# Expert phase: weight-ready and output-ready semaphores renumbered from one, with the separate first-expert semaphore folded in

A Trainium2 kernel in raw Bass, reviewed for correctness before it was run.

## The reference

~~~python
import numpy as np
import jax
import jax.numpy as jnp
def _softmax(x, axis=-1):
    return jax.nn.softmax(x, axis=axis)
def _gelu(x):
    return jax.nn.gelu(x, approximate=True)
def _silu(x):
    return jax.nn.silu(x)
def _sigmoid(x):
    return jax.nn.sigmoid(x)
def _layernorm(x, axis=-1, eps=1e-05):
    m = jnp.mean(x, axis=axis, keepdims=True)
    v = jnp.var(x, axis=axis, keepdims=True)
    return (x - m) / jnp.sqrt(v + eps)
def _scatter_add(tgt, idx, src, axis=0):
    return tgt.at[idx].add(src)
def _segment_sum(src, seg, n):
    return jax.ops.segment_sum(src, seg, n)
kernel_name = 'mk_xattn_ffn_d1_seqx_r4_12dc73'
def setup_inputs(seed: int=0):
    np.random.seed(seed)
    _w = jnp.asarray
    def _rec_inputs():
        import jax
        import jax.numpy as jnp
        _rk = jax.random.key(seed)
        x = 7.22e-05 + 1 * jax.random.normal(jax.random.fold_in(_rk, 1), (32, 128, 256), jnp.float32)
        _lenS = 128 - jax.random.randint(jax.random.fold_in(_rk, 7), (32,), 0, max(1, 128 // 4) + 1, jnp.int32)
        _lenS2 = 128 - jax.random.randint(jax.random.fold_in(_rk, 8), (32,), 0, max(1, 128 // 4) + 1, jnp.int32)
        _ctx_768P = jax.random.normal(jax.random.fold_in(_rk, 11), (32, 16, 192), jnp.float32)
        _ctx_768c = jax.random.dirichlet(jax.random.fold_in(_rk, 511), 0.3 * jnp.ones((16,), jnp.float32), (32, 128))
        _ctx_768t = jnp.einsum('bsk,bkd->bsd', _ctx_768c, _ctx_768P)
        _ctx_768t = _ctx_768t * jax.lax.rsqrt(jnp.mean(jnp.square(_ctx_768t)) + 1e-12) * 0.953939
        ctx_768 = 2.09791e-05 + 1.00001 * (_ctx_768t + 0.3 * jax.random.normal(jax.random.fold_in(_rk, 611), (32, 128, 192), jnp.float32))
        return (x, ctx_768)
    x, ctx_768 = _rec_inputs()
    def _L0_xattn_setup():
        import jax, jax.numpy as jnp
        import numpy as np
        HEADS = 16
        DIM_HEAD = 64
        key = jax.random.key(seed)
        ks = jax.random.split(key, 7)
        B, Nq, Dq = (4, 512, 256)
        Nk, Dc = (256, 192)
        inner = HEADS * DIM_HEAD
        sq = 1.0 / np.sqrt(Dq)
        sc = 1.0 / np.sqrt(Dc)
        si = 1.0 / np.sqrt(inner)
        return {'x': jax.random.normal(ks[0], (B, Nq, Dq), dtype=jnp.float32), 'context': jax.random.normal(ks[1], (B, Nk, Dc), dtype=jnp.float32), 'Wq': jax.random.normal(ks[2], (Dq, inner), dtype=jnp.float32) * sq, 'Wk': jax.random.normal(ks[3], (Dc, inner), dtype=jnp.float32) * sc, 'Wv': jax.random.normal(ks[4], (Dc, inner), dtype=jnp.float32) * sc, 'Wo': jax.random.normal(ks[5], (inner, Dq), dtype=jnp.float32) * si, 'bo': jax.random.normal(ks[6], (Dq,), dtype=jnp.float32) * 0.01}
    _L0_xattn_all = _L0_xattn_setup()
    _L0_xattn_in = {k: v for k, v in _L0_xattn_all.items() if k in ('Wq', 'Wk', 'Wv', 'Wo', 'bo')}
    del _L0_xattn_all
    def _L0_ffn_setup():
        import jax, jax.numpy as jnp
        import numpy as np
        D = 256
        H = 1024
        E = 8
        B = 2
        T = 512
        LN_EPS = 1e-05
        def _layer_norm(r, gamma, beta):
            mu = jnp.mean(r, axis=-1, keepdims=True)
            var = jnp.mean(jnp.square(r - mu), axis=-1, keepdims=True)
            return (r - mu) * jax.lax.rsqrt(var + LN_EPS) * gamma + beta
        key = jax.random.key(seed)
        ks = jax.random.split(key, 9)
        s_in = 1.0 / np.sqrt(D)
        s_hid = 1.0 / np.sqrt(H)
        x = jax.random.normal(ks[0], (B, T, D), dtype=jnp.float32)
        Wg = jax.random.uniform(ks[1], (D, E), jnp.float32, -s_in, s_in)
        bg = jax.random.uniform(ks[2], (E,), jnp.float32, -s_in, s_in)
        W1 = jax.random.uniform(ks[3], (E, D, H), jnp.float32, -s_in, s_in)
        b1 = jax.random.uniform(ks[4], (E, H), jnp.float32, -s_in, s_in)
        W2 = jax.random.uniform(ks[5], (E, H, D), jnp.float32, -s_hid, s_hid)
        b2 = jax.random.uniform(ks[6], (E, D), jnp.float32, -s_hid, s_hid)
        gamma = jnp.ones((D,), jnp.float32)
        beta = jnp.zeros((D,), jnp.float32)
        return {'x': x, 'Wg': Wg, 'bg': bg, 'W1': W1, 'b1': b1, 'W2': W2, 'b2': b2, 'gamma': gamma, 'beta': beta}
    _L0_ffn_all = _L0_ffn_setup()
    _L0_ffn_in = {k: v for k, v in _L0_ffn_all.items() if k in ('Wg', 'bg', 'W1', 'b1', 'W2', 'b2', 'gamma', 'beta')}
    del _L0_ffn_all
    return {'x': x, 'ctx_768': ctx_768, 'L0_xattn_Wq': _L0_xattn_in['Wq'], 'L0_xattn_Wk': _L0_xattn_in['Wk'], 'L0_xattn_Wv': _L0_xattn_in['Wv'], 'L0_xattn_Wo': _L0_xattn_in['Wo'], 'L0_xattn_bo': _L0_xattn_in['bo'], 'L0_ffn_Wg': _L0_ffn_in['Wg'], 'L0_ffn_bg': _L0_ffn_in['bg'], 'L0_ffn_W1': _L0_ffn_in['W1'], 'L0_ffn_b1': _L0_ffn_in['b1'], 'L0_ffn_W2': _L0_ffn_in['W2'], 'L0_ffn_b2': _L0_ffn_in['b2'], 'L0_ffn_gamma': _L0_ffn_in['gamma'], 'L0_ffn_beta': _L0_ffn_in['beta']}
def reference(x, ctx_768, L0_xattn_Wq, L0_xattn_Wk, L0_xattn_Wv, L0_xattn_Wo, L0_xattn_bo, L0_ffn_Wg, L0_ffn_bg, L0_ffn_W1, L0_ffn_b1, L0_ffn_W2, L0_ffn_b2, L0_ffn_gamma, L0_ffn_beta):
    import jax
    import jax.numpy as jnp
    def _L0_xattn_ref(x, context, Wq, Wk, Wv, Wo, bo):
        import jax, jax.numpy as jnp
        import numpy as np
        HEADS = 16
        DIM_HEAD = 64
        B, Nq, _ = x.shape
        Nk = context.shape[1]
        h, dh = (HEADS, DIM_HEAD)
        q = (x @ Wq).reshape(B, Nq, h, dh)
        k = (context @ Wk).reshape(B, Nk, h, dh)
        v = (context @ Wv).reshape(B, Nk, h, dh)
        scale = 1.0 / jnp.sqrt(jnp.asarray(dh, dtype=x.dtype))
        scores = jnp.einsum('bqhd,bkhd->bhqk', q, k) * scale
        attn = jax.nn.softmax(scores, axis=-1)
        out = jnp.einsum('bhqk,bkhd->bqhd', attn, v).reshape(B, Nq, h * dh)
        return out @ Wo + bo
    def _L0_ffn_ref(x, Wg, bg, W1, b1, W2, b2, gamma, beta):
        import jax, jax.numpy as jnp
        import numpy as np
        D = 256
        H = 1024
        E = 8
        B = 2
        T = 512
        LN_EPS = 1e-05
        def _layer_norm(r, gamma, beta):
            mu = jnp.mean(r, axis=-1, keepdims=True)
            var = jnp.mean(jnp.square(r - mu), axis=-1, keepdims=True)
            return (r - mu) * jax.lax.rsqrt(var + LN_EPS) * gamma + beta
        logits = jnp.einsum('btd,de->bte', x, Wg) + bg
        top2_vals, top2_idx = jax.lax.top_k(logits, 2)
        scores = jax.nn.softmax(top2_vals, axis=-1)
        onehot = jax.nn.one_hot(top2_idx, E, dtype=x.dtype)
        combine = jnp.einsum('btk,btke->bte', scores, onehot)
        h = jnp.einsum('btd,edh->bteh', x, W1) + b1[None, None]
        h = jax.nn.gelu(h, approximate=False)
        y = jnp.einsum('bteh,ehd->bted', h, W2) + b2[None, None]
        out = jnp.einsum('bted,bte->btd', y, combine)
        return _layer_norm(x + out, gamma, beta)
    x = x + _L0_xattn_ref(_layernorm(x, axis=-1), ctx_768, L0_xattn_Wq, L0_xattn_Wk, L0_xattn_Wv, L0_xattn_Wo, L0_xattn_bo)
    x = x + _L0_ffn_ref(_layernorm(x, axis=-1), L0_ffn_Wg, L0_ffn_bg, L0_ffn_W1, L0_ffn_b1, L0_ffn_W2, L0_ffn_b2, L0_ffn_gamma, L0_ffn_beta)
    return x
_drawn_inputs = setup_inputs
def setup_inputs(seed=0):
    import zlib
    import numpy as np
    out = dict(_drawn_inputs(seed))
    spreads = {'L0_ffn_gamma': (1.0, 0.2), 'L0_ffn_beta': (0.0, 0.1)}
    factors = {'L0_xattn_bo': 5.381, 'L0_ffn_bg': 4.153, 'L0_ffn_b1': 8.0, 'L0_ffn_b2': 8.0}
    for name, (base, spread) in spreads.items():
        noise = np.random.default_rng([zlib.crc32(name.encode()), seed]).standard_normal(out[name].shape)
        drawn = base * np.exp(spread * noise) if base else spread * noise
        out[name] = jnp.asarray(drawn.astype(out[name].dtype))
    for name, factor in factors.items():
        out[name] = (out[name] * factor).astype(out[name].dtype)
    return out
~~~

## The kernel before

This version passed the check below.

Parts that the change does not touch are left out, as marked.

~~~python
from contextlib import ExitStack
import concourse.bass as bass
from concourse import mybir
F32 = mybir.dt.float32
F32R = mybir.dt.float32r
BF16 = mybir.dt.bfloat16
I32 = mybir.dt.int32
U32 = mybir.dt.uint32
ALU = mybir.AluOpType
ACT = mybir.ActivationFunctionType
AX_X = mybir.AxisListType.X
P = 128
B, D, DC = 32, 256, 192
HEADS, DH = 16, 64
INNER = HEADS * DH
GB = 4
GT = GB * P
NG = B // GB
NM = INNER // P
KD = D // P
E, H = 8, 1024
KH = H // P
REGION = B * P + P
SLOTS = (2 * B * P + E * (P - 1)) // P + 1
RING = 2
WIDE = KD * H
TILE_BITS = 7
assert KD * H == KH * D and 1 << TILE_BITS == P
EPS = 1e-5
CELLS = 16
RSQRT_SEED = 0x5F3759DF
# ... lines 32 to 41 left out
ROUTING_STEPS = {0: ["z0", "z1"], 2: ["logits"], 4: ["rank"]}
FIRST, LATER, LAST = pair_bank_order(False), pair_bank_order(True), ["z0", "z1", "logits", "rank"]
# ... lines 44 to 54 left out
def build(nc, x, ctx_in, Wq, Wk, Wv, Wo, bo, Wg, bg, W1, b1, W2, b2, gamma, beta, out):
    x2_dram = nc.dram_tensor("x2_dram", (B * P, D), F32).ap()
    z_dram = nc.dram_tensor("z_dram", (B * P, D), F32).ap()
    routed_in = nc.dram_tensor("routed_in", (E * REGION + P, D), F32).ap()
    routed_out = nc.dram_tensor("routed_out", (SLOTS * P, D), F32).ap()
    with ExitStack() as whole:
        def keep(name, shape, dt):
            return whole.enter_context(nc.sbuf_tensor(name, shape, dt))
# ... lines 63 to 71 left out
        combine(nc, x2_dram, z_dram, routed_out, gamma, beta, places_all, weights_all, cells, out)
def carry(eng, cell):
    return eng.tensor_tensor(cell[:, 0:1], cell[:, 1:2], cell[:, 1:2], ALU.add)
class Links:
    def __init__(self, eng, sem, before=0):
        self.eng, self.sem, self.before, self.n = eng, sem, before, 0
    def __call__(self, ins):
        self.n += 1
        ins.then_inc(self.sem, 1)
        self.eng.wait_ge(self.sem, self.before + self.n)
def rsqrt_and_shift(nc, link, mv, t, rstd, shift):
    v, a = t[:, 0:GB], t[:, GB:2 * GB]
# ... lines 84 to 95 left out
def attention(nc, x, ctx_in, Wq, Wk, Wv, Wo, bo, Wg, bg, x2_dram, z_dram, routed_in,
              ident, places_all, weights_all, chosen_sum, ones_b, cells):
    with ExitStack() as ctx:
        def sb(name, shape, dt=F32):
            return ctx.enter_context(nc.sbuf_tensor(name, shape, dt))
        def psum(name, shape):
            return ctx.enter_context(nc.psum_tensor(name, shape, F32))
        def sem(name):
            return ctx.enter_context(nc.semaphore(name))
# ... lines 105 to 163 left out
        block = ctx.enter_context(nc.Block())
        def take(eng, name, g):
            b, n = pair_bank(name, g)
            if not (isinstance(n, int) and n == 0):
                eng.wait_ge(free[b], n)
            return b
        def filled(eng, name, g):
            b, n = pair_bank(name, g)
            eng.wait_ge(full[b], n + 1)
            return b
        def drained(eng, name, g, taken=None):
            b, n = pair_bank(name, g)
            if b != taken:
                eng.wait_ge(free[b], n + 1)
        @block.sync
        def _(sp):
            def load_x(g):
                sp.dma_start(xin[:, :, :], x[bass.ds(g * GB, GB), :, :].rearrange("b p d -> p b d")).then_inc(x_in, 16)
            def load_c(g):
                src = ctx_in[bass.ds(g * GB, GB), :, :]
# ... lines 184 to 187 left out
            with sp.Fori(1, NG) as g:
# ... lines 189 to 193 left out
                sp.wait_ge(x2_ready, GB * g)
                sp.dma_start(x2_dram[bass.ds(row, GT), :].rearrange("(b p) d -> p b d", p=P), x2[:, :, :]).then_inc(x2_stored, 16)
                sp.wait_ge(z_ready, g)
                sp.dma_start(z_dram[bass.ds(row, GT), :].rearrange("(b p) d -> p b d", p=P), z[:, :, :]).then_inc(z_stored, 16)
            sp.wait_ge(x2_ready, GB * NG)
            last = (NG - 1) * GT
# ... lines 200 to 205 left out
        def _(pool):
# ... lines 207 to 222 left out
            def group(g):
# ... lines 224 to 231 left out
                pool.tensor_tensor(x_bo[:, :, :], xin[:, :, :], bo_all[:, :].unsqueeze(1).to_broadcast([P, GB, D]),
                                   ALU.add).then_inc(x_used, 1)
            def normalise_out(g):
                pool.wait_ge(norm2_ready, g)
# ... lines 236 to 242 left out
            def scatter(g, picks):
# ... lines 244 to 246 left out
                for b, k in picks:
                    pool.indirect_dma_start(
                        out=routed_in, out_offset=bass.IndirectOffsetOnAxis(ap=places[:, b, k:k + 1], axis=0),
                        in_=z[:, b, :], in_offset=None).then_inc(scattered, 16)
            def steps(g):
                for m in range(NM):
# ... lines 253 to 271 left out
        def _(act):
            def halves(n):
                return stage[:, n % 2, 0:INNER], stage[:, n % 2, INNER:2 * INNER]
            act.dma_start(stage[:, 0, 0:INNER], Wv[0:P, :]).then_inc(w_in[0], 16)
            act.dma_start(stage[0:DH, 0, INNER:], Wv[P:DC, :]).then_inc(w_in[0], 16)
            act.dma_start(stage[DH:P, 0, INNER:], Wv[P:DC, :]).then_inc(w_in[0], 16)
            act.dma_start(stage[:, 1, 0:INNER], Wk[0:P, :]).then_inc(w_in[1], 16)
            act.dma_start(stage[0:DH, 1, INNER:], Wk[P:DC, :]).then_inc(w_in[1], 16)
            act.dma_start(stage[DH:P, 1, INNER:], Wk[P:DC, :]).then_inc(w_in[1], 16)
            act.dma_start(bo_all[:, :], bo.rearrange("(a n) -> a n", a=1).to_broadcast([P, D])).then_inc(small_in, 16)
            act.dma_start(bg_all[:, :], bg.rearrange("(a n) -> a n", a=1).to_broadcast([P, E])).then_inc(small_in, 16)
            act.dma_start(wg[:, :, :], Wg.rearrange("(k p) e -> p k e", p=P)).then_inc(small_in, 16)
            for n, (hi, end) in enumerate(((wv_hi, wv_end), (wk_hi, wk_end))):
                act.wait_ge(w_in[n], 48)
                nc.scalar.activation(hi[:, :], halves(n)[0], ACT.Copy).then_inc(w_hi, 1)
                nc.scalar.activation(end[:, :], halves(n)[1], ACT.Copy).then_inc(w_hi, 1)
            act.wait_ge(w_ready, 1)
            act.dma_start(stage[:, 0, :].rearrange("p (k n) -> p k n", k=KD), Wq.rearrange("(k p) n -> p k n", p=P)).then_inc(w_in[2], 16)
            act.wait_ge(w_ready, 2)
            act.dma_start(stage[:, 1, :].rearrange("p (k n) -> p k n", k=NM), Wo.rearrange("(k p) n -> p k n", p=P)).then_inc(w_in[3], 16)
            act.wait_ge(w_in[2], 16)
            nc.scalar.activation(wq_hi[:, :, :].rearrange("p k n -> p (k n)"), stage[:, 0, :], ACT.Copy).then_inc(w_hi, 1)
            act.wait_ge(w_in[3], 16)
            nc.scalar.activation(wo_hi[:, :, :].rearrange("p k n -> p (k n)"), stage[:, 1, :], ACT.Copy).then_inc(w_hi, 1)
            def queries_keys(g, m):
                if not (is_first(g) and m < 2):
# ... lines 298 to 302 left out
            def group(g):
                gate = not is_first(g)
                for k, hi in enumerate((cT_hi, cT_end_hi)):
                    b = filled(act, f"c{k}", g)
                    nc.scalar.activation(hi[:, :], pair[:, b, :], ACT.Copy).then_inc(cT_hi_ready, 1)
                for j in range(2 * GB):
                    b = filled(act, f"v{j}", g)
# ... lines 310 to 353 left out
        def _(dve):
            for n, (lo, hi, end) in enumerate(((wv_lo, wv_hi, wv_end), (wk_lo, wk_hi, wk_end))):
                dve.wait_ge(w_hi, 2 * n + 2)
                nc.vector.tensor_tensor(lo[:, :], stage[:, n, 0:INNER], hi[:, :].bitcast(F32), ALU.subtract)
                nc.vector.tensor_tensor(end[DH:P, :], stage[DH:P, n, INNER:], end[DH:P, :].bitcast(F32), ALU.subtract).then_inc(w_ready, 1)
            def late_weights():
                dve.wait_ge(w_hi, 5)
                nc.vector.tensor_tensor(wq_lo[:, :, :].rearrange("p k n -> p (k n)"), stage[:, 0, :],
                                        wq_hi[:, :, :].rearrange("p k n -> p (k n)").bitcast(F32), ALU.subtract).then_inc(w_ready, 1)
                dve.wait_ge(w_hi, 6)
                nc.vector.tensor_tensor(wo_lo[:, :, :].rearrange("p k n -> p (k n)"), stage[:, 1, :],
                                        wo_hi[:, :, :].rearrange("p k n -> p (k n)").bitcast(F32), ALU.subtract).then_inc(w_ready, 1)
            def statistics(link, src):
                for b in range(GB):
# ... lines 368 to 390 left out
            def group(g, link):
# ... lines 392 to 410 left out
                for m in range(NM):
# ... lines 412 to 415 left out
                    for a in range(2):
                        link(nc.vector.tensor_reduce(row_max[:, a, :], s_ps[:, m % 2, a, :, :], AX_X, ALU.max))
                        nc.vector.tensor_tensor(probs[:, m % 2, a, :, :], s_ps[:, m % 2, a, :, :],
                                                row_max[:, a, :].unsqueeze(2).to_broadcast([P, GB, P]), ALU.subtract).then_inc(shifted, 1)
                        if a == 0 and m >= 2:
                            outputs_lo(g, m - 2)
# ... lines 422 to 434 left out
                for b in range(GB):
                    dve.wait_ge(y_full, GB * g + b + 1)
                    nc.vector.tensor_tensor(x2[:, b, :], y_ps[:, b, 0:D], x_bo[:, b, :], ALU.add).then_inc(x2_ready, 1)
            def routing(g, m, link):
                if m == 2:
# ... lines 440 to 447 left out
                    link(i)
                    nc.vector.tensor_tensor(gap[:, :], best[:, :, 1], best[:, :, 0], ALU.subtract).then_inc(gap_ready, 1)
                    for t in range(GB):
                        i = nc.vector.max_index(best_at[:, t, :], best[:, t, :], logits[:, t, :])
# ... lines 452 to 492 left out
        def _(pe):
# ... lines 494 to 543 left out
            def project_out(g, t, ms):
                rows = slice(t * P, t * P + P)
                if 0 in ms:
                    pe.wait_ge(shifted, g * (2 * NM) + (2 * NM - 2 if t < 2 else 2 * NM))
                for m in ms:
                    if (t, m) in ((0, NM - 4), (0, NM - 3), (2, NM - 2), (0, NM - 1)):
# ... lines 550 to 641 left out
LINKS_PER_GROUP = 75
def experts(nc, W1, b1, W2, b2, routed_in, routed_out, ident, places_all, chosen_sum, ones_b, cells):
    with ExitStack() as ctx:
        def sb(name, shape, dt=F32):
            return ctx.enter_context(nc.sbuf_tensor(name, shape, dt))
        def psum(name, shape):
            return ctx.enter_context(nc.psum_tensor(name, shape, F32))
        def sem(name):
            return ctx.enter_context(nc.semaphore(name))
        w1_hi, w1_lo = sb("w1_hi", [P, RING * WIDE], F32R), sb("w1_lo", [P, RING * WIDE], F32R)
        w2_hi, w2_lo = sb("w2_hi", [P, RING * WIDE], F32R), sb("w2_lo", [P, RING * WIDE], F32R)
        w1_stage, w2_stage = sb("w1_stage", [P, WIDE]), sb("w2_stage", [P, WIDE])
        w1_first, w2_first = sb("w1_first", [P, WIDE]), sb("w2_first", [P, WIDE])
        b1_all, b2_all = sb("b1_all", [P, RING * H]), sb("b2_all", [P, RING * D])
        zeros = sb("zeros", [P, D])
        counts, tiles, ends = sb("counts", [P, E]), sb("tiles", [P, E]), sb("ends", [P, E])
        tiles_i = sb("tiles_i", [P, E], I32)
        slot_no, regions = sb("slot_no", [P, SLOTS]), sb("regions", [P, E])
        passed, passed_tiles = sb("passed", [P, SLOTS, E]), sb("passed_tiles", [P, SLOTS, E])
        slot_expert, tile_no = sb("slot_expert", [P, SLOTS]), sb("tile_no", [P, SLOTS])
        move, move_step = sb("move", [P, E]), sb("move_step", [P, E])
        place_in, moved, beyond = sb("place_in", [P, 2 * B]), sb("moved", [P, 2 * B]), sb("beyond", [P, 2 * B, E])
        slot_row, half = sb("slot_row", [P, SLOTS]), sb("half", [P, SLOTS], I32)
        x_row = sb("x_row", [P, SLOTS], I32)
        owner = sb("owner", [P, SLOTS], I32)
        w_at = sb("w_at", [P, SLOTS], I32)
        b1_at, b2_at = sb("b1_at", [P, SLOTS], I32), sb("b2_at", [P, SLOTS], I32)
        end_slot = sb("end_slot", [P, E], I32)
        pad_row = sb("pad_row", [P, E], I32)
        tile = sb("tile", [P, 2, D])
        rT_hi, rT_lo = sb("rT_hi", [P, KD, P], F32R), sb("rT_lo", [P, KD, P], F32R)
        hid = sb("hid", [P, H])
        hT_hi, hT_lo = sb("hT_hi", [P, KH, P], F32R), sb("hT_lo", [P, KH, P], F32R)
        y = sb("y", [P, 2, D])
        h_ps, ht_ps = psum("h_ps", [P, 2, 512]), psum("ht_ps", [P, 2, 4, P])
        rt_ps, yo_ps, n_ps = psum("rt_ps", [P, 4, P]), psum("yo_ps", [P, 512]), psum("n_ps", [P, 512])
        no_ready, counted, chain = sem("no_ready"), sem("counted"), sem("table_chain")
        pads_ready, slots_ready = sem("pads_ready"), sem("slots_ready")
        padded, zeros_ready = sem("padded"), sem("zeros_ready")
        first_in, first_hi, first_ready = [sem("first1_in"), sem("first2_in")], sem("first_hi"), sem("first_ready")
        w1_in, w2_in, b_in, w_hi_done = sem("w1_in"), sem("w2_in"), sem("b_in"), sem("w_hi_done")
        w1_ready, w2_ready = sem("w1_ready"), sem("w2_ready")
        tile_in = [sem("tile0_in"), sem("tile1_in")]
        rt_full, rT_hi_ready, rT_ready = sem("rt_full"), sem("rT_hi_ready"), sem("rT_ready")
        h_full, h_biased, h_ready = sem("h_full"), sem("h_biased"), sem("h_ready")
        ht_full, hT_hi_ready, hT_ready = sem("ht_full"), sem("hT_hi_ready"), sem("hT_ready")
        yo_full, y_ready = sem("yo_full"), sem("y_ready")
        y_stored = [sem("y0_stored"), sem("y1_stored")]
        block = ctx.enter_context(nc.Block())
        def from_table(eng, table, s, top):
            return eng.value_load(table[0:1, bass.ds(s, 1)], min_val=0, max_val=top)
        @block.sync
        def _(sp):
            sp.dma_start(w1_first[:, :].rearrange("p (k h) -> p k h", k=KD), W1[0].rearrange("(k p) h -> p k h", p=P)).then_inc(first_in[0], 16)
            sp.dma_start(w2_first[:, :].rearrange("p (k d) -> p k d", k=KH), W2[0].rearrange("(k p) d -> p k d", p=P)).then_inc(first_in[1], 16)
            sp.wait_ge(zeros_ready, 1)
            sp.dma_start(routed_in[E * REGION:E * REGION + P, :], zeros[:, :]).then_inc(padded, 16)
            sp.wait_ge(pads_ready, 1)
            with sp.Fori(0, E) as e:
                row = from_table(sp, pad_row, e, E * REGION - P)
                sp.dma_start(routed_in[bass.ds(row, P), :], zeros[:, :]).then_inc(padded, 16)
            sp.wait_ge(slots_ready, 1)
            sp.wait_ge(padded, 16 * (E + 1))
            for s in range(2):
                row = from_table(sp, x_row, s, E * REGION)
                sp.dma_start(tile[:, s, :], routed_in[bass.ds(row, P), :]).then_inc(tile_in[s], 16)
            def load(s, j):
                row = from_table(sp, x_row, sp.snap(s + 2), E * REGION)
                sp.wait_ge(rt_full, s + 1)
                sp.dma_start(tile[:, j, :], routed_in[bass.ds(row, P), :]).then_inc(tile_in[j], 16)
            def store(s, j):
                row = s * P if isinstance(s, int) else sp.snap(s * P)
                sp.wait_ge(y_ready, s + 1)
                sp.dma_start(routed_out[bass.ds(row, P), :], y[:, j, :]).then_inc(y_stored[j], 16)
            load(0, 0)
            load(1, 1)
            with sp.Fori(0, SLOTS // 2 - 2) as i:
                for j in range(2):
                    s = sp.snap(i * 2 + j)
                    load(sp.snap(s + 2), j)
                    store(s, j)
            for s in range(SLOTS - 4, SLOTS):
                store(s, s % 2)
            sp.wait_ge(y_stored[0], 16 * (SLOTS // 2))
            sp.wait_ge(y_stored[1], 16 * (SLOTS // 2))
        @block.gpsimd
        def _(pool):
            def load_weights(e):
                one = bass.ds(e, 1)
                pool.dma_start(w1_stage[:, :].rearrange("p (k h) -> p k h", k=KD), W1[one, :, :].rearrange("a (k p) h -> p (a k) h", p=P)).then_inc(w1_in, 16)
                pool.dma_start(w2_stage[:, :].rearrange("p (k d) -> p k d", k=KH), W2[one, :, :].rearrange("a (k p) d -> p (a k) d", p=P)).then_inc(w2_in, 16)
            def load_biases(e, r):
                one = bass.ds(e, 1)
                pool.dma_start(b1_all[:, r * H:r * H + H], b1[one, :].to_broadcast([P, H])).then_inc(b_in, 16)
                pool.dma_start(b2_all[:, r * D:r * D + D], b2[one, :].to_broadcast([P, D])).then_inc(b_in, 16)
            load_weights(1)
            pool.memset(zeros[:, :], 0.0).then_inc(zeros_ready, 1)
            pool.iota(slot_no[:, :], [[1, SLOTS]], base=0, channel_multiplier=0,
                      allow_small_or_imprecise_dtypes=True).then_inc(no_ready, 1)
            pool.iota(regions[:, :], [[REGION, E]], base=0, channel_multiplier=0,
                      allow_small_or_imprecise_dtypes=True).then_inc(no_ready, 1)
            load_biases(0, 0)
            pool.wait_ge(b_in, 32)
            load_biases(1, 1)
            def split(e, r):
                at = slice(r * WIDE, r * WIDE + WIDE)
                for n, (hi, lo, stage, came, ready) in enumerate(((w1_hi, w1_lo, w1_stage, w1_in, w1_ready),
                                                                  (w2_hi, w2_lo, w2_stage, w2_in, w2_ready))):
                    pool.wait_ge(came, 16 * e)
                    carry(pool, cells[:, 5 + n, :])
                    pool.tensor_scalar(hi[:, at], stage[:, :], 1.0, 0.0, ALU.mult, ALU.add).then_inc(w_hi_done, 1)
                    pool.wait_ge(b_in, 32 * e + 32)
                    pool.wait_ge(w_hi_done, 2 * e - 1 + n)
                    pool.tensor_tensor(lo[:, at], stage[:, :], hi[:, at].bitcast(F32), ALU.subtract).then_inc(ready, 1)
            def weights(e, r, more):
                done = from_table(pool, end_slot, pool.snap(e - RING) if not isinstance(e, int) else e - RING, SLOTS)
                pool.wait_ge(y_ready, done)
                carry(pool, cells[:, 7, :])
                load_biases(e, r)
                split(e, r)
                if more:
                    after(e)
            def after(e):
                pool.wait_ge(w1_ready, e)
                pool.wait_ge(w2_ready, e)
                load_weights(e + 1 if isinstance(e, int) else pool.snap(e + 1))
            split(1, 1)
            after(1)
            pool.wait_ge(slots_ready, 1)
            with pool.Fori(1, E // 2 - 1) as i:
                weights(pool.snap(i * 2), 0, True)
                weights(pool.snap(i * 2 + 1), 1, True)
            weights(E - 2, 0, True)
            weights(E - 1, 1, False)
        @block.scalar
        def _(act):
            for n, (hi, stage) in enumerate(((w1_hi, w1_first), (w2_hi, w2_first))):
                act.wait_ge(first_in[n], 16)
                nc.scalar.activation(hi[:, 0:WIDE], stage[:, :], ACT.Identity).then_inc(first_hi, 1)
            def high_inputs(s):
                act.wait_ge(rt_full, s + 1)
# ... lines 783 to 794 left out
            high_hidden(0)
            with act.Fori(1, SLOTS - 1) as s:
                gelu(s)
                high_inputs(act.snap(s + 1))
                high_hidden(s)
            gelu(SLOTS - 1)
            high_hidden(SLOTS - 1)
        @block.vector
        def _(dve):
            link = Links(dve, chain)
            dve.wait_ge(counted, 1)
            link(nc.vector.tensor_copy(counts[:, :], n_ps[:, 0:E]))
            dve.wait_ge(no_ready, 2)
            nc.vector.tensor_tensor(pad_row[:, :], counts[:, :], regions[:, :], ALU.add).then_inc(pads_ready, 1)
            link(nc.vector.tensor_scalar(tiles_i[:, :], counts[:, :], float(P - 1), None, ALU.add))
            link(nc.vector.tensor_scalar(tiles_i[:, :], tiles_i[:, :], TILE_BITS, None, ALU.logical_shift_right))
            link(nc.vector.tensor_copy(tiles[:, :], tiles_i[:, :]))
            link(nc.vector.tensor_copy(ends[:, 0:1], tiles[:, 0:1]))
            for e in range(1, E):
                link(nc.vector.tensor_tensor(ends[:, e:e + 1], ends[:, e - 1:e], tiles[:, e:e + 1], ALU.add))
            nc.vector.tensor_copy(end_slot[:, :], ends[:, :])
            link(nc.vector.tensor_tensor(passed[:, :, :], slot_no[:, :].unsqueeze(2).to_broadcast([P, SLOTS, E]),
                                         ends[:, :].unsqueeze(1).to_broadcast([P, SLOTS, E]), ALU.is_ge))
            nc.vector.tensor_reduce(slot_expert[:, :], passed[:, :, :], AX_X, ALU.add)
            link(nc.vector.tensor_tensor(passed_tiles[:, :, :], passed[:, :, :],
                                         tiles[:, :].unsqueeze(1).to_broadcast([P, SLOTS, E]), ALU.mult))
            link(nc.vector.tensor_reduce(tile_no[:, :], passed_tiles[:, :, :], AX_X, ALU.add))
            link(nc.vector.tensor_tensor(tile_no[:, :], slot_no[:, :], tile_no[:, :], ALU.subtract))
            link(nc.vector.tensor_scalar(tile_no[:, :], tile_no[:, :], float(P), None, ALU.mult))
            link(nc.vector.scalar_tensor_tensor(out=slot_row[:, :], in0=slot_expert[:, :], scalar=float(REGION),
                                                in1=tile_no[:, :], op0=ALU.mult, op1=ALU.add))
            nc.vector.tensor_scalar(x_row[:, :], slot_row[:, :], float(E * REGION), None, ALU.min)
            link(nc.vector.tensor_scalar(owner[:, :], slot_expert[:, :], float(E - 1), None, ALU.min))
            link(nc.vector.tensor_scalar(half[:, :], owner[:, :], RING - 1, None, ALU.bitwise_and))
            nc.vector.tensor_scalar(w_at[:, :], half[:, :], float(WIDE), None, ALU.mult)
            nc.vector.tensor_scalar(b1_at[:, :], half[:, :], float(H), None, ALU.mult)
            nc.vector.tensor_scalar(b2_at[:, :], half[:, :], float(D), None, ALU.mult).then_inc(slots_ready, 1)
            for n, (lo, hi, stage) in enumerate(((w1_lo, w1_hi, w1_first), (w2_lo, w2_hi, w2_first))):
                dve.wait_ge(first_hi, n + 1)
                nc.vector.tensor_tensor(lo[:, 0:WIDE], stage[:, :], hi[:, 0:WIDE].bitcast(F32), ALU.subtract).then_inc(first_ready, 1)
            dve.wait_ge(b_in, 64)
            dve.wait_ge(slots_ready, 1)
            def low_inputs(s):
                dve.wait_ge(rT_hi_ready, s + 1)
                nc.vector.tensor_tensor(rT_lo[:, :, :], rt_ps[:, 0:KD, :], rT_hi[:, :, :].bitcast(F32), ALU.subtract).then_inc(rT_ready, 1)
            def low_hidden(s):
                for a in range(2):
                    dve.wait_ge(hT_hi_ready, 2 * s + a + 1)
                    nc.vector.tensor_tensor(hT_lo[:, 4 * a:4 * a + 4, :], ht_ps[:, a, :, :],
                                            hT_hi[:, 4 * a:4 * a + 4, :].bitcast(F32), ALU.subtract).then_inc(hT_ready, 1)
            def bias_hidden(s):
                at = from_table(dve, b1_at, s, (RING - 1) * H)
                ats = [dve.snap(at + 512 * a) for a in range(2)]
                for a in range(2):
                    dve.wait_ge(h_full, 2 * s + a + 1)
                    nc.vector.tensor_tensor(hid[:, 512 * a:512 * a + 512], h_ps[:, a, :], b1_all[:, bass.ds(ats[a], 512)], ALU.add).then_inc(h_biased, 1)
            def outputs(s, j):
                at = from_table(dve, b2_at, s, (RING - 1) * D)
                if not (isinstance(s, int) and s < 2):
                    dve.wait_ge(y_stored[j], (s // 2) * 16 if isinstance(s, int) else s * 8 - 8 * j)
                dve.wait_ge(yo_full, s + 1)
                nc.vector.tensor_tensor(y[:, j, :], yo_ps[:, 0:D], b2_all[:, bass.ds(at, D)], ALU.add).then_inc(y_ready, 1)
            def step(s, j, more=True):
                bias_hidden(s)
                if more:
                    low_inputs(s + 1 if isinstance(s, int) else dve.snap(s + 1))
                if not (isinstance(s, int) and s == 0):
                    outputs(s - 1 if isinstance(s, int) else dve.snap(s - 1), 1 - j)
                low_hidden(s)
            def places_out():
# ... lines 865 to 875 left out
                link(nc.vector.tensor_reduce(moved[:, :], beyond[:, :, :], AX_X, ALU.add))
                nc.vector.tensor_tensor(flat, place_in[:, :], moved[:, :], ALU.add)
            low_inputs(0)
            step(0, 0)
            step(1, 1)
            places_out()
            step(2, 0)
            with dve.Fori(1, SLOTS // 2 - 1) as i:
                step(dve.snap(i * 2 + 1), 1)
                step(dve.snap(i * 2 + 2), 0)
            step(SLOTS - 1, 1, False)
            outputs(SLOTS - 1, 1)
        @block.tensor
        def _(pe):
            mm, tr = nc.tensor.matmul, nc.tensor.transpose
            mm(n_ps[:, 0:E], ones_b[:, :], chosen_sum[:, :], start=True, stop=True).then_inc(counted, 1)
            def three(out, a_hi, a_lo, b_hi, b_lo, start, stop):
                mm(out, a_hi, b_hi, start=start, stop=False)
                mm(out, a_hi, b_lo, start=False, stop=False)
                return mm(out, a_lo, b_hi, start=False, stop=stop)
            def transpose_inputs(s, j):
                pe.wait_ge(tile_in[j], (s // 2 + 1) * 16 if isinstance(s, int) else s * 8 + (16 - 8 * j))
                for k in range(KD):
                    i = tr(rt_ps[:, k, :], tile[:, j, k * P:k * P + P], ident[:, :])
                i.then_inc(rt_full, 1)
            def hidden(s):
                at = from_table(pe, w_at, s, (RING - 1) * WIDE)
                expert = from_table(pe, owner, s, E - 1)
                ats = [pe.snap(at + 512 * n) for n in range(4)]
                pe.wait_ge(w1_ready, expert)
                pe.wait_ge(rT_ready, s + 1)
                for a in range(2):
                    if not (isinstance(s, int) and s == 0):
                        pe.wait_ge(h_biased, 2 * s + a - 1)
                    for k in range(KD):
                        cols = bass.ds(ats[2 * k + a], 512)
                        i = three(h_ps[:, a, :], rT_hi[:, k, :], rT_lo[:, k, :], w1_hi[:, cols], w1_lo[:, cols], k == 0, k == KD - 1)
                    i.then_inc(h_full, 1)
            def transpose_hidden(s):
                for a in range(2):
                    pe.wait_ge(h_ready, 2 * s + a + 1)
                    for k in range(4):
                        i = tr(ht_ps[:, a, k, :], hid[:, (4 * a + k) * P:(4 * a + k) * P + P], ident[:, :])
                    i.then_inc(ht_full, 1)
            def outputs(s):
                at = from_table(pe, w_at, s, (RING - 1) * WIDE)
                expert = from_table(pe, owner, s, E - 1)
                ats = [pe.snap(at + D * k) for k in range(KH)]
                pe.wait_ge(w2_ready, expert)
                if not (isinstance(s, int) and s == 0):
                    pe.wait_ge(y_ready, s)
                for k in range(KH):
                    if k % 4 == 0:
                        pe.wait_ge(hT_ready, 2 * s + 1 + k // 4)
                    cols = bass.ds(ats[k], D)
                    i = three(yo_ps[:, 0:D], hT_hi[:, k, :], hT_lo[:, k, :], w2_hi[:, cols], w2_lo[:, cols], k == 0, k == KH - 1)
                i.then_inc(yo_full, 1)
            def step(s, j):
                hidden(s)
                if not (isinstance(s, int) and s == SLOTS - 1):
                    transpose_inputs(s + 1 if isinstance(s, int) else pe.snap(s + 1), 1 - j)
                if not (isinstance(s, int) and s == 0):
                    outputs(s - 1 if isinstance(s, int) else pe.snap(s - 1))
                transpose_hidden(s)
            transpose_inputs(0, 0)
            pe.wait_ge(slots_ready, 1)
            pe.wait_ge(first_ready, 2)
            step(0, 0)
            with pe.Fori(0, SLOTS // 2 - 1) as i:
                step(pe.snap(i * 2 + 1), 1)
                step(pe.snap(i * 2 + 2), 0)
            step(SLOTS - 1, 1)
            outputs(SLOTS - 1)
def combine(nc, x2_dram, z_dram, routed_out, gamma, beta, places_all, weights_all, cells, out):
    with ExitStack() as ctx:
        def sb(name, shape, dt=F32):
            return ctx.enter_context(nc.sbuf_tensor(name, shape, dt))
        def sem(name):
            return ctx.enter_context(nc.semaphore(name))
        gamma_all, beta_all = sb("gamma_all", [P, D]), sb("beta_all", [P, D])
        rows = sb("rows", [P, 2, GB, 2], U32)
        y = sb("y_rows", [P, 2, GB, 2, D])
# ... lines 958 to 971 left out
        def _(sp):
            sp.dma_start(gamma_all[:, :], gamma.rearrange("(a n) -> a n", a=1).to_broadcast([P, D])).then_inc(params_in, 16)
            sp.dma_start(beta_all[:, :], beta.rearrange("(a n) -> a n", a=1).to_broadcast([P, D])).then_inc(params_in, 16)
            def load(g, j):
                row = g * GT if isinstance(g, int) else sp.snap(g * GT)
                if not isinstance(g, int):
                    sp.wait_ge(result_ready, g - 1)
                sp.dma_start(z[:, j, :, :], z_dram[bass.ds(row, GT), :].rearrange("(b p) d -> p b d", p=P)).then_inc(z_in[j], 16)
                sp.dma_start(x2[:, j, :, :], x2_dram[bass.ds(row, GT), :].rearrange("(b p) d -> p b d", p=P)).then_inc(x2_in[j], 16)
            def store(g, j):
                at = g * GB if isinstance(g, int) else sp.snap(g * GB)
                sp.wait_ge(result_ready, g + 1)
                sp.dma_start(out[bass.ds(at, GB), :, :].rearrange("b p d -> p b d"), result[:, j, :, :]).then_inc(out_stored[j], 16)
            load(0, 0)
            load(1, 1)
# ... lines 987 to 997 left out
        def _(pool):
            def gather(g, j):
# ... lines 1000 to 1003 left out
                for b in range(GB):
                    for k in range(2):
                        pool.indirect_dma_start(
                            out=y[:, j, b, k, :], out_offset=None, in_=routed_out,
                            in_offset=bass.IndirectOffsetOnAxis(ap=rows[:, j, b, k:k + 1], axis=0)).then_inc(y_in[j], 16)
            def add_beta(g, j):
                pool.wait_ge(params_in, 32)
                pool.wait_ge(x2_in[j], (g // 2 + 1) * 16 if isinstance(g, int) else g * 8 + (16 - 8 * j))
                pool.tensor_tensor(x2[:, j, :, :], x2[:, j, :, :], beta_all[:, :].unsqueeze(1).to_broadcast([P, GB, D]), ALU.add).then_inc(x2_beta_ready, 1)
            gather(0, 0)
            gather(1, 1)
# ... lines 1015 to 1036 left out
        def _(dve):
            def take_rows(g, j):
                at = g if isinstance(g, int) else dve.snap(g)
                nc.vector.tensor_copy(rows[:, j, :, :], places_all[:, bass.ds(at, 1), :, :].rearrange("p g t k -> p (g t) k")).then_inc(rows_ready, 1)
            def add_up(g, j, link):
                fixed = isinstance(g, int)
                if not (fixed and g < 2):
                    dve.wait_ge(normed_ready, g - 1)
                dve.wait_ge(z_in[j], (g // 2 + 1) * 16 if fixed else g * 8 + (16 - 8 * j))
                dve.wait_ge(y_in[j], (g // 2 + 1) * (32 * GB) if fixed else g * (16 * GB) + (32 - 16 * j) * GB)
                for k in range(2):
                    for b in range(GB):
# ... lines 1049 to 1062 left out
            def finish(g, j, link):
# ... lines 1064 to 1067 left out
                link(nc.vector.tensor_tensor(normed[:, j, :, :], normed[:, j, :, :], gamma_all[:, :].unsqueeze(1).to_broadcast([P, GB, D]), ALU.mult))
                nc.vector.tensor_tensor(result[:, j, :, :], normed[:, j, :, :], x2[:, j, :, :], ALU.add).then_inc(result_ready, 1)
            def step(g, j, link, ahead=True):
                add_up(g, j, link)
# ... lines 1072 to 1093 left out
STEP_LINKS = 16
_INS = ["x", "ctx_768", "L0_xattn_Wq", "L0_xattn_Wk", "L0_xattn_Wv", "L0_xattn_Wo", "L0_xattn_bo", "L0_ffn_Wg",
        "L0_ffn_bg", "L0_ffn_W1", "L0_ffn_b1", "L0_ffn_W2", "L0_ffn_b2", "L0_ffn_gamma", "L0_ffn_beta"]
def kernel(**inputs):
# ... lines 1098 to 1102 left out
    for name in _INS:
        a = _np.ascontiguousarray(inputs[name])
        arrays[f"in_{name}"] = a
        args.append(nc.dram_tensor(f"in_{name}", a.shape, mybir.dt.from_np(a.dtype), kind="ExternalInput").ap())
    args.append(nc.dram_tensor("out_0", (B, P, D), F32, kind="ExternalOutput").ap())
# ... lines 1108 to 1111 left out
~~~

## The change

The change drops `first_ready` and counts expert 0's weights on `w1_ready` and `w2_ready`, the semaphores that already count experts 1 to 7. A new table `need` (owner plus one) gives the tensor engine the count it must see for each slot. `y_ready` gets one opening increment when `end_slot` is written, so every runtime wait on these semaphores asks for at least 1. All waits on the three semaphores move up by one to match.

~~~diff
--- before.py
+++ after.py
@@ -663,8 +663,9 @@
         place_in, moved, beyond = sb("place_in", [P, 2 * B]), sb("moved", [P, 2 * B]), sb("beyond", [P, 2 * B, E])
         slot_row, half = sb("slot_row", [P, SLOTS]), sb("half", [P, SLOTS], I32)
         x_row = sb("x_row", [P, SLOTS], I32)
         owner = sb("owner", [P, SLOTS], I32)
+        need = sb("need", [P, SLOTS], I32)
         w_at = sb("w_at", [P, SLOTS], I32)
         b1_at, b2_at = sb("b1_at", [P, SLOTS], I32), sb("b2_at", [P, SLOTS], I32)
         end_slot = sb("end_slot", [P, E], I32)
         pad_row = sb("pad_row", [P, E], I32)
@@ -677,9 +678,9 @@
         rt_ps, yo_ps, n_ps = psum("rt_ps", [P, 4, P]), psum("yo_ps", [P, 512]), psum("n_ps", [P, 512])
         no_ready, counted, chain = sem("no_ready"), sem("counted"), sem("table_chain")
         pads_ready, slots_ready = sem("pads_ready"), sem("slots_ready")
         padded, zeros_ready = sem("padded"), sem("zeros_ready")
-        first_in, first_hi, first_ready = [sem("first1_in"), sem("first2_in")], sem("first_hi"), sem("first_ready")
+        first_in, first_hi = [sem("first1_in"), sem("first2_in")], sem("first_hi")
         w1_in, w2_in, b_in, w_hi_done = sem("w1_in"), sem("w2_in"), sem("b_in"), sem("w_hi_done")
         w1_ready, w2_ready = sem("w1_ready"), sem("w2_ready")
         tile_in = [sem("tile0_in"), sem("tile1_in")]
         rt_full, rT_hi_ready, rT_ready = sem("rt_full"), sem("rT_hi_ready"), sem("rT_ready")
@@ -687,10 +688,10 @@
         ht_full, hT_hi_ready, hT_ready = sem("ht_full"), sem("hT_hi_ready"), sem("hT_ready")
         yo_full, y_ready = sem("yo_full"), sem("y_ready")
         y_stored = [sem("y0_stored"), sem("y1_stored")]
         block = ctx.enter_context(nc.Block())
-        def from_table(eng, table, s, top):
-            return eng.value_load(table[0:1, bass.ds(s, 1)], min_val=0, max_val=top)
+        def from_table(eng, table, s, top, least=0):
+            return eng.value_load(table[0:1, bass.ds(s, 1)], min_val=least, max_val=top)
         @block.sync
         def _(sp):
             sp.dma_start(w1_first[:, :].rearrange("p (k h) -> p k h", k=KD), W1[0].rearrange("(k p) h -> p k h", p=P)).then_inc(first_in[0], 16)
             sp.dma_start(w2_first[:, :].rearrange("p (k d) -> p k d", k=KH), W2[0].rearrange("(k p) d -> p k d", p=P)).then_inc(first_in[1], 16)
@@ -710,9 +711,9 @@
                 sp.wait_ge(rt_full, s + 1)
                 sp.dma_start(tile[:, j, :], routed_in[bass.ds(row, P), :]).then_inc(tile_in[j], 16)
             def store(s, j):
                 row = s * P if isinstance(s, int) else sp.snap(s * P)
-                sp.wait_ge(y_ready, s + 1)
+                sp.wait_ge(y_ready, s + 2)
                 sp.dma_start(routed_out[bass.ds(row, P), :], y[:, j, :]).then_inc(y_stored[j], 16)
             load(0, 0)
             load(1, 1)
             with sp.Fori(0, SLOTS // 2 - 2) as i:
@@ -750,21 +751,23 @@
                     pool.wait_ge(came, 16 * e)
                     carry(pool, cells[:, 5 + n, :])
                     pool.tensor_scalar(hi[:, at], stage[:, :], 1.0, 0.0, ALU.mult, ALU.add).then_inc(w_hi_done, 1)
                     pool.wait_ge(b_in, 32 * e + 32)
+                    if isinstance(e, int) and e == 1:
+                        pool.wait_ge(ready, 1)
                     pool.wait_ge(w_hi_done, 2 * e - 1 + n)
                     pool.tensor_tensor(lo[:, at], stage[:, :], hi[:, at].bitcast(F32), ALU.subtract).then_inc(ready, 1)
             def weights(e, r, more):
-                done = from_table(pool, end_slot, pool.snap(e - RING) if not isinstance(e, int) else e - RING, SLOTS)
+                done = from_table(pool, end_slot, pool.snap(e - RING) if not isinstance(e, int) else e - RING, SLOTS + 1, 1)
                 pool.wait_ge(y_ready, done)
                 carry(pool, cells[:, 7, :])
                 load_biases(e, r)
                 split(e, r)
                 if more:
                     after(e)
             def after(e):
-                pool.wait_ge(w1_ready, e)
-                pool.wait_ge(w2_ready, e)
+                pool.wait_ge(w1_ready, e + 1)
+                pool.wait_ge(w2_ready, e + 1)
                 load_weights(e + 1 if isinstance(e, int) else pool.snap(e + 1))
             split(1, 1)
             after(1)
             pool.wait_ge(slots_ready, 1)
@@ -811,9 +814,9 @@
             link(nc.vector.tensor_copy(tiles[:, :], tiles_i[:, :]))
             link(nc.vector.tensor_copy(ends[:, 0:1], tiles[:, 0:1]))
             for e in range(1, E):
                 link(nc.vector.tensor_tensor(ends[:, e:e + 1], ends[:, e - 1:e], tiles[:, e:e + 1], ALU.add))
-            nc.vector.tensor_copy(end_slot[:, :], ends[:, :])
+            nc.vector.tensor_scalar(end_slot[:, :], ends[:, :], 1.0, None, ALU.add).then_inc(y_ready, 1)
             link(nc.vector.tensor_tensor(passed[:, :, :], slot_no[:, :].unsqueeze(2).to_broadcast([P, SLOTS, E]),
                                          ends[:, :].unsqueeze(1).to_broadcast([P, SLOTS, E]), ALU.is_ge))
             nc.vector.tensor_reduce(slot_expert[:, :], passed[:, :, :], AX_X, ALU.add)
             link(nc.vector.tensor_tensor(passed_tiles[:, :, :], passed[:, :, :],
@@ -824,15 +827,16 @@
             link(nc.vector.scalar_tensor_tensor(out=slot_row[:, :], in0=slot_expert[:, :], scalar=float(REGION),
                                                 in1=tile_no[:, :], op0=ALU.mult, op1=ALU.add))
             nc.vector.tensor_scalar(x_row[:, :], slot_row[:, :], float(E * REGION), None, ALU.min)
             link(nc.vector.tensor_scalar(owner[:, :], slot_expert[:, :], float(E - 1), None, ALU.min))
+            nc.vector.tensor_scalar(need[:, :], owner[:, :], 1.0, None, ALU.add)
             link(nc.vector.tensor_scalar(half[:, :], owner[:, :], RING - 1, None, ALU.bitwise_and))
             nc.vector.tensor_scalar(w_at[:, :], half[:, :], float(WIDE), None, ALU.mult)
             nc.vector.tensor_scalar(b1_at[:, :], half[:, :], float(H), None, ALU.mult)
             nc.vector.tensor_scalar(b2_at[:, :], half[:, :], float(D), None, ALU.mult).then_inc(slots_ready, 1)
             for n, (lo, hi, stage) in enumerate(((w1_lo, w1_hi, w1_first), (w2_lo, w2_hi, w2_first))):
                 dve.wait_ge(first_hi, n + 1)
-                nc.vector.tensor_tensor(lo[:, 0:WIDE], stage[:, :], hi[:, 0:WIDE].bitcast(F32), ALU.subtract).then_inc(first_ready, 1)
+                nc.vector.tensor_tensor(lo[:, 0:WIDE], stage[:, :], hi[:, 0:WIDE].bitcast(F32), ALU.subtract).then_inc((w1_ready, w2_ready)[n], 1)
             dve.wait_ge(b_in, 64)
             dve.wait_ge(slots_ready, 1)
             def low_inputs(s):
                 dve.wait_ge(rT_hi_ready, s + 1)
@@ -899,11 +903,11 @@
                     i = tr(rt_ps[:, k, :], tile[:, j, k * P:k * P + P], ident[:, :])
                 i.then_inc(rt_full, 1)
             def hidden(s):
                 at = from_table(pe, w_at, s, (RING - 1) * WIDE)
-                expert = from_table(pe, owner, s, E - 1)
+                needed = from_table(pe, need, s, E, 1)
                 ats = [pe.snap(at + 512 * n) for n in range(4)]
-                pe.wait_ge(w1_ready, expert)
+                pe.wait_ge(w1_ready, needed)
                 pe.wait_ge(rT_ready, s + 1)
                 for a in range(2):
                     if not (isinstance(s, int) and s == 0):
                         pe.wait_ge(h_biased, 2 * s + a - 1)
@@ -918,13 +922,13 @@
                         i = tr(ht_ps[:, a, k, :], hid[:, (4 * a + k) * P:(4 * a + k) * P + P], ident[:, :])
                     i.then_inc(ht_full, 1)
             def outputs(s):
                 at = from_table(pe, w_at, s, (RING - 1) * WIDE)
-                expert = from_table(pe, owner, s, E - 1)
+                needed = from_table(pe, need, s, E, 1)
                 ats = [pe.snap(at + D * k) for k in range(KH)]
-                pe.wait_ge(w2_ready, expert)
+                pe.wait_ge(w2_ready, needed)
                 if not (isinstance(s, int) and s == 0):
-                    pe.wait_ge(y_ready, s)
+                    pe.wait_ge(y_ready, s + 1)
                 for k in range(KH):
                     if k % 4 == 0:
                         pe.wait_ge(hT_ready, 2 * s + 1 + k // 4)
                     cols = bass.ds(ats[k], D)
@@ -938,9 +942,8 @@
                     outputs(s - 1 if isinstance(s, int) else pe.snap(s - 1))
                 transpose_hidden(s)
             transpose_inputs(0, 0)
             pe.wait_ge(slots_ready, 1)
-            pe.wait_ge(first_ready, 2)
             step(0, 0)
             with pe.Fori(0, SLOTS // 2 - 1) as i:
                 step(pe.snap(i * 2 + 1), 1)
                 step(pe.snap(i * 2 + 2), 0)
~~~

## The check

The check is the build for the chip, then a run in the instruction-level simulator with its race detector on. The run must end, and the outputs must be finite and agree with the reference within bounds. The ways it can end:

A. it passes
B. a data race: two accesses to the same memory (SBUF, PSUM or DRAM) that nothing orders, a PSUM bank conflict among them
C. a semaphore race: a wait that different increments can meet, or an increment or clear that is not ordered with a wait and can change what the wait sees
D. deadlock or hang: instructions wait on each other for ever, whether the build finds the cycle, the simulator stops, or the run times out
E. NaN or inf turns up in an output or on the way
F. wrong values: finite, but they differ from the reference by more than the check allows
G. a read of memory that was never written or still holds another tile's data, or an access out of bounds
H. the build refuses the kernel: no space, an operand or instruction that the hardware rules do not allow, or a check of the builder such as low-precision accumulation
I. the chip stops the program with an error

## The review, before the run

**`w1_ready` and `w2_ready`: two engines now increment them.** This is the riskiest part. VectorE adds 1 to each after expert 0's `lo` half (`.then_inc((w1_ready, w2_ready)[n], 1)`). GpSimd adds 1 per expert in `split`.

If GpSimd came first, the tensor engine's wait for 1 could be met by expert 1's weights while expert 0's `w1_lo` was still unwritten. The guard is `if isinstance(e, int) and e == 1: pool.wait_ge(ready, 1)`. It stands before GpSimd's first increment of each semaphore, since `ready` is `w1_ready` for n = 0 and `w2_ready` for n = 1. `split(1, 1)` is called with a Python int, so the branch is emitted. Count 1 is always VectorE's, and count e + 1 is always GpSimd's for expert e.

**Totals.** 1 + 7 = 8 on each. `need` is `min(slot_expert, 7) + 1`, so 1 to 8, which fits `from_table(pe, need, s, E, 1)`. Trailing empty slots ask for 8, which is reached. `after(e)` waits for e + 1, exactly the count once `split(e)` has finished, so the stage buffers are not reloaded early.

**Deadlock from the new GpSimd wait.** VectorE reaches its first `w1_ready` increment after `counted` (the tensor engine's first matmul), `no_ready` 2 (the two iotas, issued before `split`) and `first_hi`. `first_hi` comes from ScalarE after SP's first two DMAs. VectorE's `b_in` 64 wait comes later, and both bias loads are issued before `split`. There is no cycle.

**`y_ready`.** Only VectorE increments it: once on `end_slot`, then once per slot. After output s the count is s + 2.
- SP's `store` waits for `s + 2`: correct.
- PE `outputs(s)` waits for `s + 1`, which means output s-1 has been drained from `yo_ps`. For s = 0 inside the loop this is 1, met by the opening increment.
- GpSimd waits for `ends[e-2] + 1`. With SLOTS = 9208 // 128 + 1 = 72, `ends` is at most 71, so the wait is at most 72. The declared top is 73 and the final count is 73.
- An expert without tiles gives a wait of at least 1, which fits `least=1`.

**Removed `pe.wait_ge(first_ready, 2)`.** `hidden(0)` now waits on `w1_ready` for at least 1, and `outputs(0)` on `w2_ready` for at least 1. VectorE's increments come after `first_hi`, so both `hi` and `lo` are covered. `hidden(0)` also waits for `rT_ready` 1, which VectorE signals after both first subtractions in program order. No edge is lost.

**Ring half 0.** VectorE writes `w1_lo[:, 0:WIDE]` before its increment. GpSimd first overwrites that half in `weights(2, ...)`, after `split(1, 1)` has seen the increment and `y_ready` has passed expert 0. Bias ordering through `b_in` before the `lo` increment is unchanged.

**Tables.** `need` reads `owner` after the `link` on `owner`. Its reader waits for `slots_ready`, carried by the later `b2_at`; `w_at` already relies on the same pattern. `end_slot` reads `ends` after its link, and GpSimd reads it after `slots_ready`. The Trainium skill's VectorE page warns that a same-engine read after a write needs a semaphore; both new reads have one.

**Numerics and build.** Both table additions are small integers in fp32 written to int32, exact by the same VectorE page. `need` costs 288 bytes per partition, while the large buffers of this phase come to about 135 KiB. One semaphore fewer is allocated. The expressions `s + 2` and `e + 1` have the same form as earlier ones such as `32 * e + 32`. No visible line still uses `first_ready`.

**Least trusted place:** the shared increments on `w1_ready` and `w2_ready`, which hold only because of the `e == 1` guard. It is placed correctly in both passes of the loop over n.

Chances: A 90%, B 2%, C 4%, D 2%, E 0.3%, F 0.5%, G 0.3%, H 0.7%, I 0.2%.

Forecast: A.

## The result

The version passed the check.

## Which parts matter

Each of these was run through the same check:

- the change without its part at lines 765 to 815 (from `pool.wait_ge(w1_ready, e)`) of the kernel before: failed with a data race ("RaceCondition: Single-core race (core 0) / WRITE(w2_stage) without proper synchronization with prior op READ(w2_stage) which is Pool instruction #315, but this WRITE is only synchronized with Pool instructions through #314. The current op is SDMA packets on SWDGE queue 0 (qPoolDynamic) engines 0,1,2,3,4,5,6,7,8,9,10,11,12,13,14,15 (#71 on engine 0). / Prior Instruction I-3200 :  PL TensorTensor wait:S[w_hi_done]>=2 out=[dt.float32r@w2_lo_set+2048:[[4096, 128], [1, 2048]]] in=[dt.float32@w2_stage_set:[[2048, 128], [1, 2048]], dt.float32@w2_hi_set+2048:[[4")

## Why

The change puts expert 0 on the same count as the other experts and gives `y_ready` an opening increment, so each wait on the three semaphores must match a new total.

**Stage buffers.** `after(e)` starts the DMA for expert e+1 into `w1_stage` and `w2_stage`, which `split(e)` has just read. VectorE's expert-0 increment is count 1 and GpSimd's increment for expert e is count e+1. The waits `pool.wait_ge(w1_ready, e + 1)` and `pool.wait_ge(w2_ready, e + 1)` are therefore met only once the subtractions of `split(e)` are done.

The run with lines 765 to 815 left out decides this place. It kept the old threshold `e` and failed with a race on `w2_stage`. The prior read in the report waits for `S[w_hi_done]>=2`. That is `2 * e - 1 + n` with e = 1 and n = 1, and the output offset 2048 is `r * WIDE` with r = 1. So the read is the second subtraction of `split(1, 1)`, and the unordered write fits `load_weights(2)` from `after(1)`. The old wait for 1 was met by VectorE's expert-0 increment and said nothing about GpSimd's own read.

**Count 1 belongs to VectorE.** `pool.wait_ge(ready, 1)` under `e == 1` precedes GpSimd's first increment of each semaphore. Without it, expert 1's increment could meet the tensor engine's wait for expert 0 before `w1_lo[:, 0:WIDE]` was written. The `rT_ready` wait that follows in `hidden` would still come after VectorE's subtractions in its program order. Not run.

**Tensor engine waits.** `need` is `owner` plus one, 1 to 8, against a total of 1 + 7 = 8. Slots of expert 0 wait for 1 on `w1_ready` in `hidden` and on `w2_ready` in `outputs`. That takes over what `pe.wait_ge(first_ready, 2)` did. With `owner` still in the wait, each expert would have been allowed through one increment early. Not run.

**`y_ready`.** The `end_slot` instruction adds 1 and each of 72 slots adds 1, for a total of 73. `store(s)` waits for `s + 2`, so the last store needs 73. The part left out also contained the `end_slot` line, so that run had no opening increment either.

By reading, that omission would also hang. In code order, the tensor engine reaches `pe.wait_ge(y_ready, s + 1)` for slot 0 inside its loop, before the matmuls that raise `yo_full`. VectorE's first slot increment stands after `dve.wait_ge(yo_full, s + 1)`. The tensor engine would wait for VectorE and VectorE for the tensor engine. No run shows this: the one run without the opening increment ended with the race.

**What is not settled.** The left-out part joins two edits, and the report names only the stage race. The guard, `need` and the shifted `y_ready` waits are held up by the passing run and by counting.

## On a chip

The pass leaves open whether VectorE's unincremented write of `need` is always visible when the later `b2_at` increment reaches `slots_ready`. The Trainium skill's VectorE page (DVE Perf Modes) reports stale same-engine reads without a semaphore but does not treat this pattern, and the kernel already used it for `w_at`. No chip run is shown.

## The review in hindsight

The forecast was right. The deciding step was counting both writers together: "Count 1 is always VectorE's, and count e + 1 is always GpSimd's for expert e." From it the review drew that `after(e)` waits for "exactly the count once `split(e)` has finished, so the stage buffers are not reloaded early". The run with that part left out failed with a race that fits such an unordered reload, so the line proved load-bearing.

The review also closed the possible hang by following VectorE back through `counted`, `no_ready` and `first_hi`, and it worked out 72 slots and a final `y_ready` of 73.

Its least trusted place was the shared increments on `w1_ready` and `w2_ready`, which it rested on the `e == 1` guard. No run left that guard out, so the runs neither confirm nor refute the ranking. No real flaw shows.

## What to carry to other kernels

When a second producer is added to a counting semaphore, redo every threshold, including waits that protect a buffer about to be reloaded. Here, in the run that kept the old thresholds in `after(e)`, the new producer's increment could meet them, and nothing ordered the reload of a stage buffer after the read of it. Write down which producer owns each count, and find the line that keeps them in that order.
